# A change to a kernel

A Trainium2 kernel in raw Bass. Each change is traced through the code before it is run; then its result is given, and at the end why.

## The inputs

From the reference program:

~~~python
kernel_name = 'mk_rec_standalone_d1_rec_r8_85f9b7'
~~~

The reference program's inputs, by name, type and shape:

~~~text
r_sequence_ids: int32 [2048, 200]
r_retrieved_indices: int32 [2048, 50]
L0_rec_item_embeddings: float32 [12500, 512]
L0_rec_W_rec: float32 [512, 512]
L0_rec_b_rec: float32 [512]
L0_rec_gate_W: float32 [512, 1024]
L0_rec_gate_b: float32 [512]
L0_rec_proj_W: float32 [12500, 512]
L0_rec_proj_b: float32 [12500]
~~~

## The kernel

This version passes the check below. Parts that the changes do not touch are left out, as marked.

~~~python
import itertools
from collections import deque
from contextlib import ExitStack
import concourse.bass as bass
from concourse import mybir
F32 = mybir.dt.float32
F16 = mybir.dt.float16
I32 = mybir.dt.int32
U8 = mybir.dt.uint8
ALU = mybir.AluOpType
ACT = mybir.ActivationFunctionType
AX = mybir.AxisListType
P = 128
G = 512
KH = 4
H = 512
QUAD = 4
UNIT = 8
RING = 6
STAGE = 3
CVT = 3
SLOT = 2
GROUPS = 7
LANES = 2
LANE = 4
SUMMED = 4
NORM = 14
NORM_CHUNKS = 7
ROWS = 4
ROW_SLOTS = 3
BANKS = 5
COUNT_BANKS = 3
ABSENT = 512.0
F16_TOP = 14
EXP_BIAS = 127
USER, TURN, GATE = range(3)
FIRST_TURN = [(kind, m) for kind in (TURN, USER, GATE) for m in range(KH)]
FIRST_USER = [(kind, m) for kind in (USER, TURN, GATE) for m in range(KH)]
ORDER = {0: FIRST_TURN, 1: FIRST_USER, 2: FIRST_USER, 3: FIRST_USER}
PASS = {
    0: dict(pool=10, pieces=(6, 7, 8, 9, 12, 13, 14, 15, 21, 22, 23, 24), square=16, sum=17, high=19, low=19, diff=20,
            mix=26, fsum=28, flow=29),
    1: dict(pool=33, pieces=(35, 36, 36, 37, 38, 38, 39, 39, 46, 46, None, None), square=40, sum=41, high=42, low=42,
            diff=43),
}
LOGITS = {
    1: dict(pieces=(None,) * 10 + (0, 0), mix=0, fsum=4, flow=5),
    2: dict(pool=108, pieces=(110, 112, 114, 116, 124, 125, 126, 127, 139, 141, 143, 145), square=129, sum=131, high=132,
            low=134, diff=136, mix=147, fsum=152, flow=154),
    3: dict(pool=172, pieces=(174, 176, 178, 180, 256, 257, 258, 259, 269, 271, 273, 275), square=261, sum=263, high=264,
            low=266, diff=268, mix=277, fsum=283, flow=285),
}
WEIGHTS = dict(sum=1, high=(3, 3, 4), low=(3, 3, 4))
STRIPS = dict(square=(34, 36), sum=(36, 38), high=(38, 41), low=(41, 44))
ADDS_PASS = (0, 28, 56, 114)
ADDS_END = 246
class Plan:
    def __init__(self, seq_len, top_k, users, items, hidden):
        self.seq_len, self.top_k = seq_len, top_k
        self.users, self.items, self.hidden = users, items, hidden
        self.low_seq = seq_len - P
        self.chunks = -(-items // P)
        self.pairs = self.chunks // 2
        self.groups = users // G
        self.blocks = users // P
        self.quads = G // QUAD
        self.units = G // UNIT
        self.width = next(n for n in range(512, 0, -1) if items % n == 0)
        self.strips = items // self.width
        self.rounds = top_k // SLOT
        self.copies = 32
        assert self.chunks == 2 * self.pairs == NORM * NORM_CHUNKS and hidden == H
        assert self.groups == 4 and self.rounds * SLOT == top_k
        assert self.items + self.copies - 1 <= self.chunks * P
        self.place_batches()
    def quads_by(self, i, half=1):
        return max(0, min(self.quads, (2 * i + half - 5) * self.quads // 90))
    def units_by(self, i):
        return min(self.units, self.quads_by(i + 1) // 2 + 1)
    def place_batches(self):
# ... lines 81 to 84 left out
        lane = LANE // SLOT
        free = deque((group, None) for group in range(LANES * lane, GROUPS))
        free += [(group, ("lane", 1)) for group in range(lane, LANES * lane)]
        free.append((GROUPS, ("low",)))
        late = deque()
        uses = [0] * (GROUPS + 4)
# ... lines 91 to 113 left out
def pooling_program(nc, pl, ids, ret_ids, emb, w_rec_t, b_rec, w_gate_t, b_gate, proj_t, proj_b,
                    emb_parts, pool_dram, ret_dram, out):
    NQ, NP, NG, NB, K = pl.chunks, pl.pairs, pl.groups, pl.blocks, pl.top_k
    NS, W = pl.strips, pl.width
    GROUP_BLOCKS = G // P
    TURNS = 3 * NS
    STEPS = [(t, half * GROUP_BLOCKS + j) for half in range(2) for t in range(2) for j in range(GROUP_BLOCKS)]
    STEPS += [(t, j) for t in range(2, TURNS) for j in range(2 * GROUP_BLOCKS if t < NS else GROUP_BLOCKS)]
    LAST = len(STEPS)
    def ended(t):
        return 1 + max(n for n, (turn, j) in enumerate(STEPS) if turn <= t)
    strip_steps = {"square": {9: 2}, "sum": {10: 2}, "high": {12: 2}, "low": {12: 2}}
    for t in range(3, TURNS):
        begun = STEPS.index((t - 1, 0))
        if t < NS:
            strip_steps["square"][begun] = t
            strip_steps["sum"][begun + 2] = t
        strip_steps["high"][begun + (3 if t <= NS else 0)] = t
        strip_steps["low"][begun + (4 if t <= NS else 1)] = t
    def group_of_step(t, j):
        return j // GROUP_BLOCKS if t < NS else t // NS + 1
    with ExitStack() as scope:
        def sem(name):
            return scope.enter_context(nc.semaphore(name))
        def sb(name, shape, dt):
            return scope.enter_context(nc.sbuf_tensor(name, shape, dt))
# ... lines 140 to 146 left out
        recip = sb("recip", [P, G], F32)
# ... lines 148 to 155 left out
        small = sb("small", [P, 4], F32)
# ... lines 157 to 165 left out
        def part_of(tile, at, bytes_, dt):
            return tile[:, at:at + bytes_].bitcast(dt)
# ... lines 168 to 214 left out
        SW = KH * W
# ... lines 216 to 233 left out
        pooled_ps = scope.enter_context(nc.psum_tensor("pooled_ps", [P, KH, 512], F32))
        count_ps = scope.enter_context(nc.psum_tensor("count_ps", [P, COUNT_BANKS, 512], F32))
        spare_ps = scope.enter_context(nc.psum_tensor("spare_ps", [P, 512], F32))
# ... lines 237 to 251 left out
        present_counted = sem("present_counted")
        recip_made = sem("recip_made")
        early_in = [sem(f"early_in{s}") for s in range(STAGE)]
        stage_in = [sem(f"stage_in{s}") for s in range(STAGE)]
# ... lines 256 to 308 left out
        def wait_pair(eng, p):
            g, i = divmod(p, NP)
            if i == NP - 1:
                eng.wait_ge(pooled_done, KH * (g + 1))
            else:
                eng.wait_ge(pair_pooled, g * (NP - 1) + i + 1)
        def staged(i):
            if STAGE <= i < 2 * STAGE:
                return early_stage[:, i - STAGE]
            return stage[:, i % STAGE]
        def staged_in(i):
            if STAGE <= i < 2 * STAGE:
                return early_in[i - STAGE], 16
            return stage_in[i % STAGE], 16 * (1 if i < STAGE else i // STAGE)
        def ring_loads(p):
            return sum(1 for q in range(NP, p + 1) if q % RING == p % RING)
        def wait_ret_stored(eng, block):
            if block < SUMMED:
                eng.wait_ge(lane_stored[block], 16)
            else:
                eng.wait_ge(ret_stored[block % 2], 16 * ((block - SUMMED) // 2 + 1))
        def lane_landed(block, a):
            turns = 1 if block < LANES else block - LANES + 2
            return 16 * turns * len(range(a, K, LANE))
        def adds_by_pass(g, i):
            if g <= 0:
                return 0
            return ADDS_PASS[g - 1] + min(ADDS_PASS[g] - ADDS_PASS[g - 1], (i + 1) * (ADDS_PASS[g] - ADDS_PASS[g - 1]) // 47)
        def products(places, at):
            cost = {USER: 3 * KH, TURN: KH, GATE: 6 * KH}
            return sum(cost[ORDER[g][piece][0]] for g, place in places.items() for piece in range(12)
                       if "pieces" in place and place["pieces"][piece] == at)
        pass_work = list(itertools.accumulate(16 + products(PASS, i) for i in range(NP)))
        block_work = list(itertools.accumulate(3 * KH + products(LOGITS, n) for n in range(ADDS_END + 1)))
        def adds_in_last(i):
            first, last = ADDS_PASS[NG - 2:NG]
            return first + (last - first) * pass_work[i] // pass_work[-1]
        def adds_by_block(n):
            first, last = ADDS_PASS[NG - 1], len(pl.adds)
            return first if n < 0 else first + (last - first) * block_work[min(n, ADDS_END)] // block_work[-1]
        parts = emb_parts.rearrange("p (c t h) -> p c t h", t=2, h=H)
        table = emb.rearrange("p (c h) -> p c h", h=H)
        proj = proj_t.rearrange("(k p) i -> p k i", p=P)
        block0 = scope.enter_context(nc.Block())
        @block0.sync
        def _(sp):
            def load_ids(g):
                if g > 0:
                    sp.wait_ge(ids_ready, g)
                sp.dma_start(raw, ids[:, g]).then_inc(ids_in, 16)
            def load_stage(i):
                sp.dma_start(staged(i), table[:, 2 * i:2 * i + 2]).then_inc(staged_in(i)[0], 16)
            def store_parts(i):
                sp.wait_ge(low_made, i + 1)
                sp.dma_start(parts[:, 2 * i:2 * i + 2], ring_v[:, i % RING]).then_inc(ring_stored[i % RING], 16)
            def load_parts(p):
                i = p % NP
                wait_pair(sp, p - RING)
                if p - RING < NP:
                    sp.wait_ge(ring_stored[p % RING], 16 * ((p - RING) // RING + 1))
                sp.wait_ge(ring_stored[i % RING], 16 * (i // RING + 1))
                sp.dma_start(ring_v[:, p % RING], parts[:, 2 * i:2 * i + 2]).then_inc(ring_in[p % RING], 16)
            def store_pool(g):
                sp.wait_ge(pooled_moved, KH * (g + 1))
                sp.dma_start(pool_dram[g], pool_out).then_inc(pool_stored, 16)
            def load_pool(g):
                sp.wait_ge(pool_stored, 16 * (g + 1))
                if g > 0:
                    sp.wait_ge(fused_low, g)
                else:
                    sp.wait_ge(weight_low, 3)
                sp.dma_start(pool_t, pool_dram[g]).then_inc(pool_in, 16)
            def load_strip(t):
                c = t % NS
                if t >= 2:
                    sp.wait_ge(strip_low, t - 1)
                sp.dma_start(strip[:, t % 2], proj[:, :, c * W:(c + 1) * W]).then_inc(strip_in[t % 2], 16)
            def load_bias(t):
                c = t % NS
                if t >= 2:
                    sp.wait_ge(logits_moved, ended(t - 2))
                sp.dma_start(bias[:, t % 2], proj_b.rearrange("(a n) -> a n", a=1)[:, c * W:(c + 1) * W]
                             .broadcast_to((P, W))).then_inc(bias_in[t % 2], 16)
# ... lines 392 to 412 left out
            for g in range(1, NG):
                for i in range(NP):
                    load_parts(g * NP + i)
                    if i == 12:
                        store_pool(g - 1)
                    if i == 20 and g == 1:
                        load_ids(3)
                    if g == NG - 2:
                        if i == 38:
                            sp.wait_ge(cvt_made, g * NP + 32)
                            sp.dma_start(raw_gate, w_gate_t.rearrange("(k p) n -> p k n", p=P)).then_inc(gate_in, 16)
                        if i == 46:
                            sp.wait_ge(cvt_made, g * NP + 40)
                            sp.dma_start(raw_rec, w_rec_t.rearrange("(k p) n -> p k n", p=P)).then_inc(rec_in, 16)
                    if g == NG - 1:
                        if i == 10:
                            load_pool(0)
                        if i == 36:
                            load_pool(1)
                        if i == 34:
                            sp.wait_ge(cvt_made, (NG - 1) * NP + strip_pairs)
                            load_strip(0)
                            load_strip(1)
            sp.wait_ge(cvt_made, (NG - 1) * NP + bias_pairs)
            load_bias(0)
            store_pool(NG - 1)
            for t in range(TURNS):
                if t + 2 < TURNS:
                    load_strip(t + 2)
                if t == 4:
                    load_pool(2)
                if t == 20:
                    load_pool(3)
# ... lines 446 to 448 left out
        def _(pool):
            source = emb.rearrange("p (c h) -> (p c) h", h=H)
            def column(block, n):
                return bass.IndirectOffsetOnAxis(ret_rows[:, block * K + n:block * K + n + 1], 0)
            def gather_batch(block, r):
                group = pl.group_of[block, r]
                event = pl.freed_by[block, r]
                if event is not None:
                    kind = event[0]
                    if kind == "low":
                        pool.wait_ge(low_made, NP)
                    elif kind == "cvt":
# ... lines 461 to 465 left out
                for a in range(SLOT):
                    pool.indirect_dma_start(slots[group][:, a], None, source, column(block, r * SLOT + a))\
                        .then_inc(gather_in[group], 16)
            def store_ret(block):
                pool.wait_ge(ret_made, block - SUMMED + 1)
                pool.dma_start(ret_dram[:, block], slots[pl.group_of[block, 0]][:, 0]).then_inc(ret_stored[block % 2], 16)
            def store_lane(block):
                pool.wait_ge(lane_made, block + 1)
                pool.dma_start(ret_dram[:, block], gathered[:, block % LANES * LANE if block < LANES else 0])\
                    .then_inc(lane_stored[block], 16)
            def gather_lane(block, turn):
                lane = block if block < LANES else 0
                for n in range(turn * LANE, min(turn * LANE + LANE, K)):
                    a = n % LANE
                    to, landed = gathered[:, lane * LANE + a], sum_in[lane][a]
                    if turn == 0:
                        pool.indirect_dma_start(to, None, source, column(block, n)).then_inc(landed, 16)
                    else:
                        pool.wait_ge(landed, lane_landed(block, a) - 16 * len(range(a, K, LANE)) + 16 * turn)
                        pool.indirect_dma_start(to, None, source, column(block, n), compute_op=ALU.add).then_inc(landed, 16)
            pool.iota(columns_i, [[1, P]], base=0, channel_multiplier=0)
            pool.iota(last_row_i, [[0, 1]], base=0, channel_multiplier=1)
# ... lines 488 to 504 left out
            def load_ret(g):
                assert stored >= 4 * g + 4
                for block in range(4 * g, 4 * g + 4):
                    wait_ret_stored(pool, block)
                if g == 0:
                    pool.wait_ge(quad_counted, NG * pl.quads)
                else:
                    pool.wait_ge(gate_used, g)
                pool.dma_start(ret_raw, ret_dram[:, 4 * g:4 * g + 4]).then_inc(raw_in, 16)
            stored = SUMMED
            for index, (block, r) in enumerate(pl.batches):
# ... lines 516 to 537 left out
                event = pl.freed_by[block, r]
                if event is not None and event[0] == "add":
                    while stored < NB and event[1] > pl.last_add[stored]:
                        store_ret(stored)
# ... lines 542 to 548 left out
        def _(dve):
            def prepare_ids(g):
                dve.drain()
                dve.wait_ge(ids_in, 16 * (g + 1))
                dve.tensor_scalar(chunk_of, raw, -1.0, None, ALU.add)
                dve.tensor_scalar(chunk_key, raw, 0.0, ABSENT, ALU.is_equal, ALU.mult)
                if g > 0:
                    dve.wait_ge(present_counted, g)
                dve.tensor_scalar(present[:], raw, 0.0, None, ALU.not_equal)
                dve.drain()
                dve.tensor_scalar(clamped, chunk_of, 0.0, float(pl.items - 1), ALU.max, ALU.min)
                dve.drain()
                dve.tensor_scalar(raw, clamped, P - 1, None, ALU.bitwise_and)
                dve.tensor_scalar(clamped, clamped, 7, None, ALU.logical_shift_right)
                dve.drain()
                dve.tensor_tensor(row_key, raw, chunk_key, ALU.add)
# ... lines 565 to 567 left out
            def make_hots(n):
                u = n % pl.units
                if n >= 2:
                    dve.wait_ge(quad_counted, 2 * (n - 1))
                rk = row_key[:, u * 16:u * 16 + 16].rearrange("p (k a v) -> p k a v", a=1, v=2)
                ck = chunk_key[:, u * 16:u * 16 + 16].rearrange("p (k a v) -> p k a v", a=1, v=2)
                cols = pair_columns[:].rearrange("p (a c) v -> p a c v", a=1)
                dve.tensor_tensor(row_hots[:, n % 2], cols.broadcast_to((P, 8, P, 2)),
                                  rk.broadcast_to((P, 8, P, 2)), ALU.is_equal)
                dve.tensor_tensor(chunk_hots[:, n % 2], cols[:, :, 0:NQ].broadcast_to((P, 8, NQ, 2)),
                                  ck.broadcast_to((P, 8, NQ, 2)), ALU.is_equal).then_inc(hots_made, 1)
            def split_low(i):
                dve.wait_ge(high_made, i + 1)
                dve.scalar_tensor_tensor(ring_v[:, i % RING, :, 1, :], staged(i), small[:, 1:2],
                                         ring_v[:, i % RING, :, 0, :], ALU.mult, ALU.subtract).then_inc(low_made, 1)
            def make_recip(g):
                dve.wait_ge(present_counted, g + 1)
                dve.drain()
                dve.tensor_scalar(recip[:], spare_ps[:], 1.0, None, ALU.max)
                dve.drain()
                dve.reciprocal(recip[:], recip[:])
                dve.drain()
                dve.tensor_scalar(recip[:], recip[:], small[:, 2:3], None, ALU.mult)
                dve.drain().then_inc(recip_made, 1)
            def move_pooled(g):
                if g > 0:
                    dve.wait_ge(pool_stored, 16 * g)
                for m in range(KH):
                    dve.wait_ge(pooled_done, KH * g + m + 1)
                    dve.tensor_tensor(pool_out[:, m], pooled_ps[:, m], recip[:], ALU.mult).then_inc(pooled_moved, 1)
            def finish_lane(block):
                at = (block if block < LANES else 0) * LANE
                for a in range(LANE):
                    dve.wait_ge(sum_in[at // LANE][a], lane_landed(block, a))
                dve.tensor_tensor(gathered[:, at:at + 2], gathered[:, at:at + 2], gathered[:, at + 2:at + 4], ALU.add)
                dve.drain()
                dve.tensor_tensor(gathered[:, at], gathered[:, at], gathered[:, at + 1], ALU.add).then_inc(lane_made, 1)
            def add_batch(k):
                block, r = pl.adds[k]
                total, more = pl.group_of[block, 0], pl.group_of[block, r]
                if r == 1:
                    dve.wait_ge(gather_in[total], 16 * SLOT * pl.landed[block, 0])
                dve.wait_ge(gather_in[more], 16 * SLOT * pl.landed[block, r])
                dve.drain()
                dve.tensor_tensor(slots[total], slots[total], slots[more], ALU.add).then_inc(added, 1)
                if r == pl.rounds - 1:
                    dve.drain()
                    dve.tensor_tensor(slots[total][:, 0], slots[total][:, 0], slots[total][:, 1], ALU.add)\
                        .then_inc(ret_made, 1)
            def users_over_rows(g):
                dve.wait_ge(dense_moved, 12 * g + 8)
                dve.drain()
                dve.tensor_tensor(user_t, user_t, ret_t, ALU.subtract)
            def mix(g, part):
                dve.drain()
                if part == 0:
                    dve.wait_ge(dense_moved, 12 * (g + 1))
                    dve.tensor_tensor(user_t, user_t, gate_t, ALU.mult)
                    dve.drain().then_inc(gate_used, 1)
                else:
                    dve.tensor_tensor(user_t, user_t, ret_t, ALU.add).then_inc(fused_made, 1)
            def scale_fused(g):
                dve.wait_ge(fused_summed, g + 1)
                dve.drain()
                scale_from_squares(dve, spare_ps[:, 4 + g:5 + g], expo[:], fused_scale[:, g:g + 1],
                                   fused_unscale[:, g:g + 1])
                dve.drain().then_inc(fused_scaled, 1)
            def fused_part(g, part):
                return fused[g // 2][:, part, :, (g % 2) * G:(g % 2 + 1) * G]
            def low_fused(g):
                dve.wait_ge(fused_high, g + 1)
                dve.scalar_tensor_tensor(fused_part(g, 1), user_t, fused_scale[:, g:g + 1], fused_part(g, 0),
                                         ALU.mult, ALU.subtract).then_inc(fused_low, 1)
            def scale_strip(c):
                dve.wait_ge(strip_summed, c + 1)
                dve.drain()
                scale_from_squares(dve, spare_ps[:, c % 2:c % 2 + 1], expo[:], strip_scale[:, c:c + 1],
                                   strip_unscale[:, c:c + 1])
                dve.drain().then_inc(strip_scaled, 1)
            def low_strip(t):
                c = t % NS
                dve.wait_ge(strip_high, t + 1)
                dve.scalar_tensor_tensor(strip_parts[:, t % 2, 1], strip[:, t % 2], strip_scale[:, c:c + 1],
                                         strip_parts[:, t % 2, 0], ALU.mult, ALU.subtract).then_inc(strip_low, 1)
            def scale_out(t, groups=None):
                c = t % NS
                first, last = groups or ((0, 2) if t < NS else (t // NS + 1, t // NS + 2))
                at = first if t < NS else 0
                dve.drain()
                dve.tensor_scalar(out_scale[:, t % 2, at:at + last - first], fused_unscale[:, first:last],
                                  strip_unscale[:, c:c + 1], None, ALU.mult)
            def scale_weights():
                dve.wait_ge(weight_summed, 1)
                for w in range(2):
                    dve.drain()
                    scale_from_squares(dve, spare_ps[:, 8 + w:9 + w], expo[:], weight_scale[:, w:w + 1],
                                       weight_unscale[:, w:w + 1])
                dve.drain()
                dve.tensor_scalar(user_unscale, weight_unscale[:, 0:1], small[:, 2:3], None, ALU.mult)
                dve.drain().then_inc(weight_scaled, 1)
            def low_weight(w):
                scale = weight_scale[:, 0:1] if w == 0 else weight_scale[:, 1:2]
                dve.wait_ge(weight_high, w + 1)
                dve.scalar_tensor_tensor(weight_parts[w][:, 1], weight_raws[w], scale, weight_parts[w][:, 0],
                                         ALU.mult, ALU.subtract).then_inc(weight_low, 1)
            def low_pool(g):
                dve.wait_ge(pool_high, g + 1)
                dve.scalar_tensor_tensor(pool_parts[:, 1], pool_t, small[:, 1:2], pool_parts[:, 0],
                                         ALU.mult, ALU.subtract).then_inc(pool_low, 1)
            def scale_both(g):
                dve.wait_ge(both_summed, g + 1)
                dve.drain()
                scale_from_squares(dve, spare_ps[:, 10 + g:11 + g], expo[:], both_scale[:, g:g + 1],
                                   gate_unscale[:, g:g + 1])
                dve.drain()
                dve.tensor_scalar(gate_unscale[:, g:g + 1], gate_unscale[:, g:g + 1], weight_unscale[:, 1:2], None, ALU.mult)
                dve.drain().then_inc(both_scaled, 1)
            def low_both(g, part):
                if part == 0:
                    dve.wait_ge(both_high, 2 * g + 1)
                    dve.scalar_tensor_tensor(user_parts[:, 1], user_t, both_scale[:, g:g + 1], user_parts[:, 0],
                                             ALU.mult, ALU.subtract).then_inc(both_low, 1)
                else:
                    dve.wait_ge(both_high, 2 * g + 2)
                    for half in range(2):
                        at = slice(half * KH // 2, (half + 1) * KH // 2)
                        dve.scalar_tensor_tensor(ret_low[half], ret_t[:, at], both_scale[:, g:g + 1], ret_high[:, at],
                                                 ALU.mult, ALU.subtract).then_inc(both_low, 1)
            def dense_step(at, places):
                if places is PASS:
                    if WEIGHTS["sum"] == at:
                        scale_weights()
                    for w in range(3):
                        if WEIGHTS["low"][w] == at:
                            low_weight(w)
                for g, place in places.items():
                    if place.get("pool") == at:
                        low_pool(g)
                    if place.get("sum") == at:
                        scale_both(g)
                    apart = 1 if g > 1 else 0
                    for part in range(2):
                        if "low" in place and place["low"] + apart * part == at:
                            low_both(g, part)
                    if place.get("diff") == at:
                        users_over_rows(g)
                    for part in range(2):
                        if "mix" in place and place["mix"] + apart * part == at:
                            mix(g, part)
                    if place.get("fsum") == at:
                        scale_fused(g)
                    if place.get("flow") == at:
                        low_fused(g)
            dve.wait_ge(columns_made, 1)
            dve.tensor_copy(pair_columns[:], columns_i.rearrange("p (c a) -> p c a", a=1).broadcast_to((P, P, 2)))
            dve.tensor_scalar(last_row_i, last_row_i, pl.copies - 1, None, ALU.bitwise_and)
            dve.drain()
            dve.tensor_scalar(last_row, last_row_i, float(pl.items - 1), None, ALU.add)
            prepare_ids(0)
            make_hots(0)
            make_hots(1)
            def make_ret_rows(first, last):
                at = slice(first * K, last * K)
                dve.tensor_scalar(wrapped[:, at], ret_rows[:, at], 0.0, float(pl.items), ALU.is_lt, ALU.mult)
                dve.drain()
                dve.tensor_tensor(wrapped[:, at], wrapped[:, at], ret_rows[:, at], ALU.add)
                dve.drain()
                dve.tensor_scalar(ret_rows[:, at], wrapped[:, at], 0.0, last_row, ALU.max, ALU.min)
                dve.drain()
                dve.tensor_scalar(chunk_i[:, at], ret_rows[:, at], 7, None, ALU.logical_shift_right)
                dve.drain()
                dve.tensor_scalar(ret_rows[:, at], ret_rows[:, at], P - 1, None, ALU.bitwise_and)
                dve.drain()
                dve.scalar_tensor_tensor(ret_rows[:, at], ret_rows[:, at], float(NQ), chunk_i[:, at], ALU.mult, ALU.add)
                dve.drain().then_inc(ret_rows_made, 1)
            dve.wait_ge(ret_ids_in, 16)
            make_ret_rows(0, LANES)
            for n in range(2, pl.units):
                make_hots(n)
                if n == 57:
                    dve.wait_ge(norm_summed, 1)
                    dve.tensor_reduce(small[:, 0:1], pooled_ps[:, 0, 0:NORM], AX.X, ALU.add)
                    dve.drain()
                    scale_from_squares(dve, small[:, 0:1], expo[:], small[:, 1:2], small[:, 2:3])
                    dve.drain().then_inc(scale_made, 1)
            split_low(0)
            split_low(1)
            split_low(2)
            prepare_ids(1)
            split_low(3)
            make_hots(pl.units)
            make_hots(pl.units + 1)
            for g in range(NG):
                if g == NG - 1:
                    move_pooled(g - 1)
                    make_recip(g)
                made = 2
                for i in range(NP):
                    if g < NG - 1 and i == 8:
                        make_recip(g)
                    if g == 0 and i == 10:
                        make_ret_rows(LANES, NB)
                    if g == 0 and i in (42, 44):
                        finish_lane((i - 42) // 2)
                    if g in (1, 2) and i == 44:
                        finish_lane(g + 1)
                    if g + 1 < NG:
                        while made < pl.units_by(i):
                            make_hots((g + 1) * pl.units + made)
                            made += 1
                    if g == 0 and 0 < i < NP - 3:
                        split_low(i + 3)
                    if g == NG - 1 and i > 0:
                        wait_pair(dve, g * NP + i - 1)
                    if g == NG - 1:
                        dense_step(i, PASS)
                        for c in range(2):
                            if STRIPS["sum"][c] == i:
                                scale_strip(c)
                            if STRIPS["low"][c] == i:
                                low_strip(c)
                        for k in range(adds_in_last(i - 1) if i > 0 else ADDS_PASS[NG - 2], adds_in_last(i)):
                            add_batch(k)
                    else:
                        for k in range(adds_by_pass(g, i - 1) if i > 0 else adds_by_pass(g - 1, NP - 1), adds_by_pass(g, i)):
                            add_batch(k)
                if g + 2 < NG:
                    move_pooled(g)
                    prepare_ids(g + 2)
                    make_hots((g + 2) * pl.units)
                    make_hots((g + 2) * pl.units + 1)
            move_pooled(NG - 1)
            dve.drain()
            scale_out(0, (0, 1))
            scale_out(1, (0, 1))
            dve.drain()
            for n, (t, j) in enumerate(STEPS):
                r, v = divmod(n, ROWS)
                if v == 0 and r >= ROW_SLOTS:
                    dve.wait_ge(rows_stored[r % ROW_SLOTS], 16 * (r // ROW_SLOTS))
                if j == 0:
                    dve.wait_ge(bias_in[t % 2], 16 * (t // 2 + 1))
                dve.wait_ge(logits_made, n + 1)
                dve.scalar_tensor_tensor(rows[:, r % ROW_SLOTS, v], logit_ps[n % BANKS][:, 0:W],
                                         out_scale[:, t % 2, j // GROUP_BLOCKS:j // GROUP_BLOCKS + 1], bias[:, t % 2],
                                         ALU.mult, ALU.add).then_inc(logits_moved, 1)
                if n in strip_steps["sum"]:
                    scale_strip(strip_steps["sum"][n])
                if n in strip_steps["low"]:
                    made = strip_steps["low"][n]
                    low_strip(made)
                    if made % NS > 0:
                        scale_out(made)
                        dve.drain()
                dense_step(n, LOGITS)
                if n == LOGITS[1]["flow"]:
                    scale_out(0, (1, 2))
                    scale_out(1, (1, 2))
                    dve.drain()
                for k in range(adds_by_block(n - 1), adds_by_block(n)):
                    add_batch(k)
                if t + 1 in (NS, 2 * NS) and n + 1 == ended(t):
                    dve.drain()
                    scale_out(t + 1)
                    dve.drain()
        @block0.scalar
        def _(act):
            def move_quad(q):
                g, k = divmod(q, pl.quads)
                act.wait_ge(quad_counted, q + 1)
                act.activation(counts_v[:, g % 2, :, k * QUAD:(k + 1) * QUAD],
                               count_ps[:, q % COUNT_BANKS, 0:QUAD * NQ].rearrange("p (u c) -> p c u", u=QUAD),
                               ACT.Copy).then_inc(quad_moved, 1)
            def square_norm(n):
                act.wait_ge(norm_in[n % 3], 16 * (n // 3 + 1))
                act.activation(norm_stage[:, n % 3], norm_stage[:, n % 3], ACT.Square, accum_out=norm[:, n:n + 1])\
                    .then_inc(norm_squared, 1)
            def split_high(i):
                act.wait_ge(*staged_in(i))
                if i >= RING:
                    wait_pair(act, i - RING)
                    act.wait_ge(ring_stored[i % RING], 16 * (i // RING))
                act.activation(ring_v[:, i % RING, :, 0, :], staged(i), ACT.Copy, scale=small[:, 1:2])\
                    .then_inc(high_made, 1)
            def widen(p):
                g, i = divmod(p, NP)
                if i == 0:
                    act.wait_ge(quad_moved, (g + 1) * pl.quads)
                if p >= CVT:
                    wait_pair(act, p - CVT)
                act.activation(cvt[:, p % CVT], counts_v[:, g % 2, 2 * i:2 * i + 2], ACT.Copy).then_inc(cvt_made, 1)
            def square_weight(w):
                act.wait_ge((rec_in, gate_in, gate_in)[w], 16)
                act.wait_ge(cvt_made, (NG - 2) * NP + 8)
                if w != 1:
                    act.wait_ge(weight_squared, 1 if w == 2 else 2)
                act.activation(weight_junk, weight_raws[w], ACT.Square, accum_out=weight_sq[:, w:w + 1])\
                    .then_inc(weight_squared, 1)
            def high_weight(w):
                act.wait_ge(weight_scaled, 1)
                if w == 2:
                    act.wait_ge(weight_low, 2)
                scale = weight_scale[:, 0:1] if w == 0 else weight_scale[:, 1:2]
                act.activation(weight_parts[w][:, 0], weight_raws[w], ACT.Copy, scale=scale).then_inc(weight_high, 1)
            def high_pool(g):
                act.wait_ge(pool_in, 16 * (g + 1))
                if g == 0:
                    act.wait_ge(weight_low, 3)
                act.activation(pool_parts[:, 0], pool_t, ACT.Copy, scale=small[:, 1:2]).then_inc(pool_high, 1)
            def move_dense(g, s):
                z = 12 * g + s
# ... lines 879 to 897 left out
            def square_both(g):
                act.wait_ge(dense_moved, 12 * g + 8)
                act.activation(user_junk, user_t, ACT.Square, accum_out=both_sq[:, 2 * g:2 * g + 1])
                act.activation(ret_junk, ret_t, ACT.Square, accum_out=both_sq[:, 2 * g + 1:2 * g + 2])\
                    .then_inc(both_squared, 1)
            def high_both(g):
                act.wait_ge(both_scaled, g + 1)
                act.activation(user_parts[:, 0], user_t, ACT.Copy, scale=both_scale[:, g:g + 1]).then_inc(both_high, 1)
                act.activation(ret_high, ret_t, ACT.Copy, scale=both_scale[:, g:g + 1]).then_inc(both_high, 1)
            def square_fused(g):
                act.wait_ge(fused_made, g + 1)
                act.activation(ret_t, user_t, ACT.Square, accum_out=fused_sq[:, g:g + 1]).then_inc(fused_squared, 1)
            def high_fused(g):
# ... lines 911 to 917 left out
                act.activation(fused[g // 2][:, 0, :, (g % 2) * G:(g % 2 + 1) * G], user_t, ACT.Copy,
                               scale=fused_scale[:, g:g + 1]).then_inc(fused_high, 1)
            def dense_step(at, places):
                if places is PASS:
                    for w in range(3):
                        if WEIGHTS["high"][w] == at:
                            high_weight(w)
                for g, place in places.items():
                    if place.get("pool") == at:
                        high_pool(g)
                    for piece in range(12):
                        if "pieces" in place and place["pieces"][piece] == at:
                            move_dense(g, piece)
                    if place.get("square") == at:
                        square_both(g)
                    if place.get("high") == at:
                        high_both(g)
                    if "mix" in place and place["mix"] + (1 if g > 1 else 0) == at:
                        square_fused(g)
                    if place.get("fsum") == at:
                        high_fused(g)
            def square_strip(c):
                act.wait_ge(strip_in[c % 2], 16 * (c // 2 + 1))
                if c > 2:
                    act.wait_ge(logits_made, ended(c - 2))
                junk = strip2_junk if c == 2 else square_junk[:, c % 2]
                act.activation(junk, strip[:, c % 2], ACT.Square, accum_out=strip_sq[:, c:c + 1])\
                    .then_inc(strip_squared, 1)
            def high_strip(t):
                c = t % NS
                act.wait_ge(strip_in[t % 2], 16 * (t // 2 + 1))
                act.wait_ge(strip_scaled, c + 1)
                if t >= 2:
                    act.wait_ge(logits_made, ended(t - 2))
                act.activation(strip_parts[:, t % 2, 0], strip[:, t % 2], ACT.Copy, scale=strip_scale[:, c:c + 1])\
                    .then_inc(strip_high, 1)
            def store_rows(r):
                t, j = STEPS[r * ROWS]
                c = t % NS
                first = group_of_step(t, j) * GROUP_BLOCKS
                act.wait_ge(logits_moved, ROWS * (r + 1))
                act.dma_start(out.rearrange("(b p) i -> p b i", p=P)[:, first:first + ROWS, c * W:(c + 1) * W],
                             rows[:, r % ROW_SLOTS]).then_inc(rows_stored[r % ROW_SLOTS], 16)
            def store_last_rows(v):
                act.wait_ge(logits_moved, LAST - ROWS + v + 1)
                act.dma_start(out.rearrange("(b p) i -> p b i", p=P)[:, pl.blocks - ROWS + v, (NS - 1) * W:],
                             rows[:, (LAST // ROWS - 1) % ROW_SLOTS, v]).then_inc(last_stored, 16)
# ... lines 965 to 1019 left out
        def _(pe):
            def count_present(g):
                pe.wait_ge(ids_ready, g + 1)
                if g > 0:
                    pe.wait_ge(recip_made, g)
                asked = present[:].rearrange("p (k t v) -> p k t v", t=2, v=2)
                for part in range(2):
                    last = pe.matmul(spare_ps[:].rearrange("p (k v) -> p k v", v=2), ones_h[:], asked[:, :, part, :],
                                     start=(part == 0), stop=(part == 1))
                last.then_inc(present_counted, 1)
            def count_quad(q):
# ... lines 1031 to 1041 left out
                last.then_inc(quad_counted, 1)
            def pool_half(g, i, half):
                p = g * NP + i
                if half == 0:
# ... lines 1046 to 1060 left out
                if i < NP - 1 and half == 1:
                    last.then_inc(pair_pooled, 1)
            def split_products(to, weights, high, low, m, first, last):
                for k in range(KH):
                    for at, (w, x) in enumerate(((0, high[k]), (0, low[k]), (1, high[k]))):
                        done = pe.matmul(to, weights[:, w, k, m * P:(m + 1) * P], x,
                                         start=(first and k == 0 and at == 0), stop=(last and k == KH - 1 and at == 2))
                return done
            def dense_piece(g, s):
# ... lines 1070 to 1083 left out
                else:
                    pe.wait_ge(both_low, 3 * g + 3)
                    high, low = ([user_parts[:, t, k] for k in range(KH)] for t in range(2))
                    split_products(to, w_gate[:, :, 0:KH], high, low, m, True, False)
                    high, low = [ret_high[:, k] for k in range(KH)], [ret_low[k // 2][:, k % 2] for k in range(KH)]
                    last = split_products(to, w_gate[:, :, KH:2 * KH], high, low, m, False, True)
                last.then_inc(dense_made, 1)
            sums_made = {"weight": 0, "both": 0, "fused": 0, "strip": 0}
            def wait_sums_read(kind):
                pe.wait_ge(recip_made, NG)
                if sums_made["weight"] > 0:
                    pe.wait_ge(weight_scaled, sums_made["weight"])
# ... lines 1096 to 1102 left out
            def sum_weights():
                wait_sums_read("weight")
                pe.wait_ge(weight_squared, 3)
                pe.matmul(spare_ps[:, 8:9], ones_f[:], weight_sq[:, 0:1], start=True, stop=True)
                pe.matmul(spare_ps[:, 9:10], ones_f[:], weight_sq[:, 1:2], start=True, stop=False)
                pe.matmul(spare_ps[:, 9:10], ones_f[:], weight_sq[:, 2:3], start=False, stop=True)\
                    .then_inc(weight_summed, 1)
            def sum_both(g):
                wait_sums_read("both")
                pe.wait_ge(both_squared, g + 1)
                pe.matmul(spare_ps[:, 10 + g:11 + g], ones_f[:], both_sq[:, 2 * g:2 * g + 1], start=True, stop=False)
                pe.matmul(spare_ps[:, 10 + g:11 + g], ones_f[:], both_sq[:, 2 * g + 1:2 * g + 2], start=False, stop=True)\
                    .then_inc(both_summed, 1)
            def sum_fused(g):
                wait_sums_read("fused")
                pe.wait_ge(fused_squared, g + 1)
                pe.matmul(spare_ps[:, 4 + g:5 + g], ones_f[:], fused_sq[:, g:g + 1], start=True, stop=True)\
                    .then_inc(fused_summed, 1)
            def dense_step(at, places):
                if places is PASS and WEIGHTS["sum"] == at:
                    sum_weights()
                for g, place in places.items():
                    for piece in range(12):
                        if "pieces" in place and place["pieces"][piece] == at:
                            dense_piece(g, piece)
                    if place.get("sum") == at:
                        sum_both(g)
                    if place.get("fsum") == at:
                        sum_fused(g)
            def sum_strip(c):
                wait_sums_read("strip")
                pe.wait_ge(strip_squared, c + 1)
                pe.matmul(spare_ps[:, c % 2:c % 2 + 1], ones_f[:], strip_sq[:, c:c + 1], start=True, stop=True)\
                    .then_inc(strip_summed, 1)
            def make_logits(n):
# ... lines 1138 to 1152 left out
                                         start=(k == 0 and at == 0), stop=(k == KH - 1 and at == 2))
                last.then_inc(logits_made, 1)
            pe.wait_ge(consts_made, 1)
            count_present(0)
            for q in range(pl.quads):
                count_quad(q)
                if q == 108:
                    pe.wait_ge(norm_squared, NORM)
                    pe.matmul(pooled_ps[:, 0, 0:NORM], ones_f[:], norm[:], start=True, stop=True)\
                        .then_inc(norm_summed, 1)
            for g in range(NG):
                counted = 0
                for i in range(NP):
                    if g == 0 and i == 0:
                        pe.wait_ge(scale_made, 1)
                    if g + 1 < NG and i == 10:
                        count_present(g + 1)
                    for half in range(2):
                        while g + 1 < NG and counted < pl.quads_by(i, half):
                            count_quad((g + 1) * pl.quads + counted)
                            counted += 1
                        pool_half(g, i, half)
                    if g == NG - 1:
                        dense_step(i, PASS)
                        for c in range(2):
                            if STRIPS["sum"][c] == i:
                                sum_strip(c)
            for n, (t, j) in enumerate(STEPS):
                make_logits(n)
                if n in strip_steps["sum"]:
                    sum_strip(strip_steps["sum"][n])
                dense_step(n, LOGITS)
def scale_from_squares(dve, squares, expo, scale, unscale):
    dve.tensor_scalar(expo, squares.bitcast(I32), 23, None, ALU.logical_shift_right)
    dve.drain()
    dve.tensor_scalar(expo, expo, float(EXP_BIAS + 2), None, ALU.add)
    dve.drain()
    dve.tensor_scalar(expo, expo, 1, None, ALU.logical_shift_right)
    dve.drain()
    dve.tensor_scalar(expo, expo, -1.0, float(2 * EXP_BIAS + F16_TOP + 1), ALU.mult, ALU.add)
    dve.drain()
    dve.tensor_scalar(expo, expo, float(2 * EXP_BIAS - 1), None, ALU.min)
    dve.drain()
    dve.tensor_scalar(scale.bitcast(I32), expo, 23, None, ALU.logical_shift_left)
    dve.drain()
    dve.tensor_scalar(expo, expo, -1.0, float(2 * EXP_BIAS), ALU.mult, ALU.add)
    dve.drain()
    dve.tensor_scalar(unscale.bitcast(I32), expo, 23, None, ALU.logical_shift_left)
def kernel(r_sequence_ids, r_retrieved_indices, L0_rec_item_embeddings, L0_rec_W_rec, L0_rec_b_rec,
           L0_rec_gate_W, L0_rec_gate_b, L0_rec_proj_W, L0_rec_proj_b):
# ... lines 1203 to 1206 left out
    table = np.asarray(L0_rec_item_embeddings)
    items, hidden = table.shape
    users, seq_len = seq.shape
    pl = Plan(seq_len, ret.shape[1], users, items, hidden)
    ids = np.zeros((P, 2, users), seq.dtype)
    ids[:, 0] = seq.T[:P]
# ... lines 1213 to 1215 left out
    emb = np.empty((pl.chunks * P, hidden), table.dtype)
    emb[:items] = table
    emb[items:] = table[-1]
    emb = np.ascontiguousarray(emb.reshape(pl.chunks, P, hidden).transpose(1, 0, 2)).reshape(P, -1)
    arrays = {
# ... lines 1221 to 1226 left out
    args = [nc.dram_tensor(name, a.shape, mybir.dt.from_np(a.dtype), kind="ExternalInput").ap()
            for name, a in arrays.items()]
    emb_parts = nc.dram_tensor("emb_parts", (P, pl.chunks * 2 * hidden), F16, kind="Internal").ap()
    pool_dram = nc.dram_tensor("pool_dram", (pl.groups, P, KH, G), F32, kind="Internal").ap()
    ret_dram = nc.dram_tensor("ret_dram", (P, pl.blocks, hidden), F32, kind="Internal").ap()
    out = nc.dram_tensor("logits", (users, items), F32, kind="ExternalOutput").ap()
# ... lines 1233 to 1236 left out
~~~

## The check

Each version is built for the chip and then run in the instruction-level simulator with its race detector on. The run must end, and the outputs must be finite and agree with the reference within bounds. A version can fail by a data race, a semaphore race, a deadlock, NaN or inf, wrong values, a read of memory that it has not written, or a refusal by the build. The simulator fills memory that was never written with NaN and refuses most reads of bytes that still belong to an earlier tile.

## Change 1, to the kernel above

~~~diff
--- before.py
+++ after.py
@@ -40,11 +40,11 @@
 PASS = {
     0: dict(pool=10, pieces=(6, 7, 8, 9, 12, 13, 14, 15, 21, 22, 23, 24), square=16, sum=17, high=19, low=19, diff=20,
             mix=26, fsum=28, flow=29),
-    1: dict(pool=33, pieces=(35, 36, 36, 37, 38, 38, 39, 39, 46, 46, None, None), square=40, sum=41, high=42, low=42,
-            diff=43),
+    1: dict(pool=34, pieces=(36, 36, 37, 37, 39, 39, 40, 40, 46, 46, None, None), square=41, sum=42, high=43, low=43,
+            diff=44),
 }
 LOGITS = {
-    1: dict(pieces=(None,) * 10 + (0, 0), mix=0, fsum=4, flow=5),
+    1: dict(pieces=(None,) * 10 + (0, 0), mix=0, fsum=3, flow=4),
     2: dict(pool=108, pieces=(110, 112, 114, 116, 124, 125, 126, 127, 139, 141, 143, 145), square=129, sum=131, high=132,
             low=134, diff=136, mix=147, fsum=152, flow=154),
     3: dict(pool=172, pieces=(174, 176, 178, 180, 256, 257, 258, 259, 269, 271, 273, 275), square=261, sum=263, high=264,
@@ -339,7 +339,8 @@
             return sum(cost[ORDER[g][piece][0]] for g, place in places.items() for piece in range(12)
                        if "pieces" in place and place["pieces"][piece] == at)
         pass_work = list(itertools.accumulate(16 + products(PASS, i) for i in range(NP)))
-        block_work = list(itertools.accumulate(3 * KH + products(LOGITS, n) for n in range(ADDS_END + 1)))
+        block_work = list(itertools.accumulate(3 * KH + products(LOGITS, n) if n > LOGITS[1]["flow"] else 0
+                                               for n in range(ADDS_END + 1)))
         def adds_in_last(i):
             first, last = ADDS_PASS[NG - 2:NG]
             return first + (last - first) * pass_work[i] // pass_work[-1]
@@ -427,7 +428,7 @@
                     if g == NG - 1:
                         if i == 10:
                             load_pool(0)
-                        if i == 36:
+                        if i == 35:
                             load_pool(1)
                         if i == 34:
                             sp.wait_ge(cvt_made, (NG - 1) * NP + strip_pairs)
@@ -580,15 +581,17 @@
                 dve.wait_ge(high_made, i + 1)
                 dve.scalar_tensor_tensor(ring_v[:, i % RING, :, 1, :], staged(i), small[:, 1:2],
                                          ring_v[:, i % RING, :, 0, :], ALU.mult, ALU.subtract).then_inc(low_made, 1)
-            def make_recip(g):
+            def make_recip(g, half):
+                at = slice(half * G // 2, (half + 1) * G // 2)
                 dve.wait_ge(present_counted, g + 1)
                 dve.drain()
-                dve.tensor_scalar(recip[:], spare_ps[:], 1.0, None, ALU.max)
-                dve.drain()
-                dve.reciprocal(recip[:], recip[:])
-                dve.drain()
-                dve.tensor_scalar(recip[:], recip[:], small[:, 2:3], None, ALU.mult)
-                dve.drain().then_inc(recip_made, 1)
+                dve.tensor_scalar(recip[:, at], spare_ps[:, at], 1.0, None, ALU.max)
+                dve.drain()
+                dve.reciprocal(recip[:, at], recip[:, at])
+                dve.drain()
+                dve.tensor_scalar(recip[:, at], recip[:, at], small[:, 2:3], None, ALU.mult)
+                if half == 1:
+                    dve.drain().then_inc(recip_made, 1)
             def move_pooled(g):
                 if g > 0:
                     dve.wait_ge(pool_stored, 16 * g)
@@ -693,18 +696,14 @@
                         at = slice(half * KH // 2, (half + 1) * KH // 2)
                         dve.scalar_tensor_tensor(ret_low[half], ret_t[:, at], both_scale[:, g:g + 1], ret_high[:, at],
                                                  ALU.mult, ALU.subtract).then_inc(both_low, 1)
-            def dense_step(at, places):
+            def dense_parts(at, places):
                 if places is PASS:
-                    if WEIGHTS["sum"] == at:
-                        scale_weights()
                     for w in range(3):
                         if WEIGHTS["low"][w] == at:
                             low_weight(w)
                 for g, place in places.items():
                     if place.get("pool") == at:
                         low_pool(g)
-                    if place.get("sum") == at:
-                        scale_both(g)
                     apart = 1 if g > 1 else 0
                     for part in range(2):
                         if "low" in place and place["low"] + apart * part == at:
@@ -714,10 +713,16 @@
                     for part in range(2):
                         if "mix" in place and place["mix"] + apart * part == at:
                             mix(g, part)
+                    if place.get("flow") == at:
+                        low_fused(g)
+            def dense_scales(at, places):
+                if places is PASS and WEIGHTS["sum"] == at:
+                    scale_weights()
+                for g, place in places.items():
+                    if place.get("sum") == at:
+                        scale_both(g)
                     if place.get("fsum") == at:
                         scale_fused(g)
-                    if place.get("flow") == at:
-                        low_fused(g)
             dve.wait_ge(columns_made, 1)
             dve.tensor_copy(pair_columns[:], columns_i.rearrange("p (c a) -> p c a", a=1).broadcast_to((P, P, 2)))
             dve.tensor_scalar(last_row_i, last_row_i, pl.copies - 1, None, ALU.bitwise_and)
@@ -760,12 +765,13 @@
             for g in range(NG):
                 if g == NG - 1:
                     move_pooled(g - 1)
-                    make_recip(g)
+                    make_recip(g, 0)
+                    make_recip(g, 1)
                 made = 2
                 for i in range(NP):
-                    if g < NG - 1 and i == 8:
-                        make_recip(g)
-                    if g == 0 and i == 10:
+                    if g < NG - 1 and i in (8, 10):
+                        make_recip(g, (i - 8) // 2)
+                    if g == 0 and i == 12:
                         make_ret_rows(LANES, NB)
                     if g == 0 and i in (42, 44):
                         finish_lane((i - 42) // 2)
@@ -780,14 +786,16 @@
                     if g == NG - 1 and i > 0:
                         wait_pair(dve, g * NP + i - 1)
                     if g == NG - 1:
-                        dense_step(i, PASS)
+                        dense_parts(i, PASS)
                         for c in range(2):
-                            if STRIPS["sum"][c] == i:
-                                scale_strip(c)
                             if STRIPS["low"][c] == i:
                                 low_strip(c)
                         for k in range(adds_in_last(i - 1) if i > 0 else ADDS_PASS[NG - 2], adds_in_last(i)):
                             add_batch(k)
+                        dense_scales(i, PASS)
+                        for c in range(2):
+                            if STRIPS["sum"][c] == i:
+                                scale_strip(c)
                     else:
                         for k in range(adds_by_pass(g, i - 1) if i > 0 else adds_by_pass(g - 1, NP - 1), adds_by_pass(g, i)):
                             add_batch(k)
@@ -819,7 +827,8 @@
                     if made % NS > 0:
                         scale_out(made)
                         dve.drain()
-                dense_step(n, LOGITS)
+                dense_scales(n, LOGITS)
+                dense_parts(n, LOGITS)
                 if n == LOGITS[1]["flow"]:
                     scale_out(0, (1, 2))
                     scale_out(1, (1, 2))
@@ -1165,7 +1174,7 @@
                 for i in range(NP):
                     if g == 0 and i == 0:
                         pe.wait_ge(scale_made, 1)
-                    if g + 1 < NG and i == 10:
+                    if g + 1 < NG and i == 13:
                         count_present(g + 1)
                     for half in range(2):
                         while g + 1 < NG and counted < pl.quads_by(i, half):
~~~

### Trace

1. Hunks in order.
- `PASS[1]`: pool 33→34, pieces to 36–40 and 46, square 41, sum 42, high/low 43, diff 44.
- `LOGITS[1]`: fsum 4→3, flow 5→4.
- `block_work` is zero up to n = 4, moving `add_batch` calls; touches `added`, `ret_made`.
- `load_pool(1)` on SP moves from i = 36 to 35; `pool_in`, `fused_low`.
- `make_recip` splits into halves of `recip` and `spare_ps`; `recip_made` only in half 1.
- DVE `dense_step` splits into `dense_parts` and `dense_scales`.
- Halves run at i = 8, 10; `make_ret_rows(LANES, NB)` moves to 12.
- In the last pass, scales and `scale_strip` follow the adds.
- In the logits loop, scales precede parts.
- PE `count_present(g + 1)` moves from 10 to 13.

2. `make_recip` halves. They cover columns 0:256 and 256:512. `recip_made` still rises once per group, on the drain after half 1, so `pe.wait_ge(recip_made, g)` covers both reads of `spare_ps`. Half 0's last multiply has no drain of its own, but half 1 begins with `dve.drain()`. Half 0 writes `recip` after `dve.drain()`, behind `move_pooled(g - 1)`. All operands are fp32, with one PSUM input.

3. Does `count_present(g + 1)` at PE i = 13 block? It needs `recip_made` ≥ g + 1 from DVE i = 10. Up to there the DVE needs `quad_counted`: `units_by(10)` = min(64, `quads_by(11)`//2 + 1), with `quads_by(11)` = 18·128//90 = 25, so 13 units. `make_hots` of unit 12 waits for 22 quads; PE reaches `quads_by(10)` = 22 at i = 10. For g = 0, `split_low(13)` needs `wait_pair(act, 7)`. All lie before PE i = 13. `prepare_ids(g + 2)` waits on `present_counted` at the pass end, and `count_quad` writes `count_ps`, a different tensor.

4. `make_ret_rows(LANES, NB)` at 12. Its readers on Pool wait in left-out lines. Could the DVE wait for later blocks' gathers before i = 12? For g = 0 `adds_by_pass` returns 0, and `finish_lane` comes at 42 and 44 for blocks 0 and 1, whose rows are made earlier. No cycle forms.

5. `load_pool(1)` at 35. The code order at i = 34 is `load_parts`, then the strips; at 35 `load_parts`, then `load_pool(1)`. It waits on `pool_stored` ≥ 32 and `fused_low` ≥ 1. `low_fused(0)` runs at DVE i = 29 and follows `low_pool(0)`, the DVE reader of `pool_t`, which itself waited on `pool_high`. SP reaches 35 after `wait_pair(sp, p - RING)`, pair 29. ACT `high_pool(1)` at 34 waits for `pool_in` ≥ 32, and the ACT driver loop is left out. In the passing version ACT waited at 33 for a load issued at SP 36, needing pair 30. Now ACT waits at 34 for SP 35, needing pair 29 and `cvt_made` ≥ 3·NP + `strip_pairs`, which SP already waited for before 36. The requirement is looser, though ACT has one more step in front of the wait.

6. `high_pool(1)` overwrites `pool_parts`, read by PE pieces of group 0. `load_pool(1)` waited on `fused_low` ≥ 1, which descends from `dense_moved` ≥ 12 through `mix(0)`. That chain orders the write.

7. Group 1 order on each engine. DVE: `low_pool` 34, `scale_strip(0)` end of 34, `scale_strip(1)` end of 36, `low_strip(0)` 41, `scale_both(1)` end of 42, `low_both` 43, `users_over_rows` and `low_strip(1)` 44. PE: `sum_strip(0)` 34, pieces 36, 36, 37, 37, 39, 39, 40, 40, `sum_both(1)` 42. ACT: moves in the same order, `square_both(1)` 41, `high_both(1)` 43. PE at 36 needs `pool_low` 2 from DVE 34, which needs pair 33 and `pool_high` 2. ACT at 43 needs `both_scaled` 2: DVE at 42 needs pair 41 and `both_summed` 2, and PE at 42 needs `both_squared` from ACT 41. The spacing 41, 42, 43 repeats the former 40, 41, 42. Piece order stays increasing, so `dense_made` and `dense_moved` keep their meaning.

8. New DVE neighbours without a drain. `users_over_rows(1)` opens with `dve.drain()` before it overwrites `user_t`, and ACT's read is covered by `dve.wait_ge(both_high, 2 * g + 2)` at 43. `low_strip(1)` after it touches only strip buffers. `low_both` reads `both_scale` after `dve.drain().then_inc(both_scaled, 1)`. Every scale function drains before it writes `expo`, and `add_batch` drains first.

9. Scales behind the adds. Can an add at i block what the scale releases? The adds wait on `gather_in`, fed by Pool, which waits on `added`, `ret_made` and, in `load_ret(1)`, `gate_used` ≥ 1 from `mix(0)` at 26. Previously these adds stood one step later than the scale but before the DVE work of i + 1. A cycle needs a gather that depends on `both_scaled`, `fused_scaled`, `weight_scaled` or `strip_scaled` of the same step. The tightest case is `scale_fused(0)` at 28, after `gate_used` has risen. `scale_both(0)` at 17 and `scale_weights` at 1 lead to `gate_used`, which adds at 18–25 already preceded. The position of `load_ret` on Pool is left out, so this rests on that margin.

10. `spare_ps` bank. The Trainium skill, "PSUM — Partial Sum Buffer", states that two engines on one bank and quadrant collide even at disjoint columns. PE sums in the last pass fall at 1, 17, 28, 34, 36, 42; each calls `wait_sums_read`, partly left out, which begins with `recip_made` ≥ 4 and `weight_scaled`. Each DVE scale sits at the same i as its sum, so PE at 36 waiting for `scale_strip(0)` at the end of DVE 34 is satisfiable. In the logits loop the sums are `sum_fused(1)` at 3 and `sum_strip(2)` at 10, read in that order. Each sum opens with `start=True`, and `sum_both`'s two matmuls are adjacent.

11. fsum 3, flow 4. `STEPS` begins (0,0..3), (1,0..3), then (0,4) at n = 8, the first use of group 1. PE `sum_fused(1)` after `make_logits(3)` needs `fused_squared` 2, from `mix(1)` at DVE n = 0. DVE at n = 3 moves logits 3, then `scale_fused(1)`; ACT `high_fused(1)` at 3; DVE n = 4 waits for `logits_made` 5, then `low_fused(1)`, then `scale_out(0, (1, 2))` with its drain. `make_logits(4)` uses bank 4 of 5 and strip 1, made at 44. `fused_unscale[:, 1]` is written at n = 3, before its read at n = 4.

12. Scales before parts in the logits loop. Sum steps 131, 263 and fsum steps 3, 152, 283 coincide with no part step of the same group.

13. `adds_by_block`. For n ≤ 4 it returns `first` = 114, equal to the value for n < 0, and it reaches `last` at `ADDS_END`, so every add runs once in order. Dropping pieces' cost 48 and 60 base units shifts the middle slightly: adds come later early on and converge at 246. `load_ret(2)` needs `ret_made` for blocks 8–11 before TURN pieces of group 2 at 124, and PE cannot run far ahead of the DVE. With total work near 3300 the lag is about 174·108/3300 ≈ 6 adds at the start and about 3 near n = 120. `pl.adds` is left out, so the margin cannot be counted. In the pass, group 1's TURN pieces move later, to 39 and 40.

14. Weighing. No printed line gives a certain fault. The riskiest new access is the DVE read of `spare_ps` at i = 10 against `count_present` at 13, closed by `pe.wait_ge(recip_made, g)`. A possible deadlock through delayed adds or the ACT wait at 34 ranks next, but the printed waits do not form one. The forecast is a pass.

Verdict before the run: it passes the check (chance of passing: 66 in 100).

### Result

The version passed the check. It also gave the right result on a Trainium2 chip.

## Why change 1 passed

A near version deadlocked:

~~~text
DeadlockException: Deadlock detected!
simulate(): machine quiescent with 15 timeline(s) still parked — deadlock:
  Core 0: PE waits for DVE, DVE waits for PE.
  Core 0: PE is stuck at I-12158 (Matmult, kernel.py:1036): recip_made (Sem116) is 0 and must be >= 1. DVE I-4302 (Drain, just before kernel.py:576) would add 1, but comes 9 instructions after I-4291, where DVE is stuck; 3 more instructions would add to it.
  Core 0: DVE is stuck at I-4291 (TensorTensor, kernel.py:576): quad_counted (Sem113) is 147 and must be >= 148. PE I-12169 (Matmul
~~~

From that version to this one:

~~~diff
--- before.py
+++ after.py
@@ -1175,5 +1175,5 @@
                     if g == 0 and i == 0:
                         pe.wait_ge(scale_made, 1)
-                    if g + 1 < NG and i == 10:
+                    if g + 1 < NG and i == 13:
                         count_present(g + 1)
                     for half in range(2):
~~~

Splitting `make_recip` moves the increment of `recip_made` from DVE step 8 to the start of step 10. `count_present(g + 1)` waits for it with `pe.wait_ge(recip_made, g)`.

Before that increment the DVE runs `make_hots` up to `units_by(9)` = 22//2 + 1 = 12 units. For g = 0 the last is n = 75, which waits for `quad_counted` ≥ 2·74 = 148.

With `i == 10`, PE stops before step 10's `count_quad` calls, at 128 + `quads_by(9)` = 128 + 19 = 147. The message shows this cycle. PE I-12158 waits for `recip_made` ≥ 1. DVE I-4291 waits for 148 at 147, and the incrementing drain I-4302 stands 9 instructions behind it.

With `if g + 1 < NG and i == 13`, PE first counts 128 + `quads_by(12)` = 156 quads, so the wait is met.

The original kernel kept `i == 10` safely. Its `make_recip` at step 8 followed only n = 72, which needs 142.

The rule comes from the code and the message: an engine's wait must stand after everything it issues that the incrementing engine needs first. The same wait keeps PE's write of `spare_ps` behind both DVE half reads.

The trace in hindsight. Step 3 decided it, but it overcounts. "`units_by(10)` … 13 units … 22 quads": `make_recip(g, 1)` opens step 10, so only `units_by(9)` = 12 units and 20 quads (148) precede it. "`split_low(13)` needs `wait_pair(act, 7)`": the last one before is `split_low(12)`, pair 6.

Step 10, "the sums are `sum_fused(1)` at 3 and `sum_strip(2)` at 10": sums also fall at 131 and 152, among others. Steps 7 and 10 put `sum_strip` and `scale_strip` at 34 and 36, which are the `square` steps; `STRIPS["sum"]` is (36, 38), so the PE sums of the last pass fall at 1, 17, 28, 36, 38 and 42. Step 13, "near 3300": the total is 3220 before the change and 3112 after. Its 174 stands for `len(pl.adds)` − 114; `pl.adds` is not printed.

Steps 4, 5, 9, 10 and 13 rested on left-out lines. The pass settles the doubts about delayed adds and the ACT wait at 34.

To carry over. When a semaphore increment moves later in one engine's loop, compute the largest count that engine waits for before the increment. Check that the waiting engine has issued that count ahead of its own wait.
